# A change to a kernel

A Trainium2 kernel in raw Bass. Each change is traced through the code before it is run; then its result is given, and at the end why.

## The inputs

From the reference program:

~~~python
kernel_name = 'mk_sandwich_d1_jaxref_r4_c83c6a'
~~~

The reference program's inputs, by name, type and shape:

~~~text
L0_attn_x: float32 [1, 4096, 512]
L0_attn_A_log: float32 [512, 16]
L0_attn_D_skip: float32 [512]
L0_attn_W_x: float32 [512, 96]
L0_attn_W_dt: float32 [64, 512]
L0_attn_b_dt: float32 [512]
L0_ffn_gate_w: float32 [512, 8]
L0_ffn_w1: float32 [8, 512, 2048]
L0_ffn_b1: float32 [8, 2048]
L0_ffn_w2: float32 [8, 2048, 512]
L0_ffn_b2: float32 [8, 512]
L0_ffn_wd: float32 [8, 512, 32]
L0_ffn_wu: float32 [8, 32, 512]
L0_ffn_sw1: float32 [512, 2048]
L0_ffn_sb1: float32 [2048]
L0_ffn_sw2: float32 [2048, 512]
L0_ffn_sb2: float32 [512]
L0_ffn_swd: float32 [512, 32]
L0_ffn_swu: float32 [32, 512]
~~~

## The kernel

This version passes the check below. Parts that the changes do not touch are left out, as marked.

~~~python
from contextlib import ExitStack
import concourse.bass as bass
from concourse import mybir
F32 = mybir.dt.float32
F32R = mybir.dt.float32r
I32 = mybir.dt.int32
ALU = mybir.AluOpType
ACT = mybir.ActivationFunctionType
AXX = mybir.AxisListType.X
P = 128
T, D = 4096, 512
NS, RANK = 16, 64
DT = D // P
CH = 512
CT = CH // P
NCH = T // CH
NT = T // P
E, K = 8, 2
CAP = int(T * 1.25 / E)
SLOTS = K * CAP
FF, LR = 4 * D, 32
# ... lines 22 to 27 stand in the diff
    eng.wait_ge(sem, value)
def pass_gate(eng, sem, value, gate):
    after(eng, sem, value)
    eng.sem_inc(gate, 1)
def prepare(nc, sem, const, early, x, A_log, D_skip, W_x, W_dt, b_dt, dt_d, dtx_d, bc_d, xT_d):
    ident, A_neg, eps, Dg = const["ident"], const["A_neg"], const["eps"], const["Dg"]
# ... lines 34 to 36 left out
        def sb(name, shape, dt=F32):
            return ctx.enter_context(nc.sbuf_tensor(name, shape, dt))
        def ring(name, n, shape):
            return [sb(f"{name}{q}", shape) for q in range(n)]
# ... lines 41 to 46 left out
        st, mv = ring("st", 2, [P, CT, 6]), ring("mv", 2, [P, CT, 2])
        sd, rstd, nmr = sb("sd", [P, CT]), ring("rstd", 2, [P, CT]), ring("nmr", 2, [P, CT])
        xpT = ring("xpT", 2, [NX + 1, CH])
        u, w1, low, lg = (sb(n, [P, DT, CH]) for n in ("a_u", "a_w1", "a_low", "a_lg"))
        dt, dx = ring("a_dt", 2, [P, DT, CH]), ring("a_dx", 2, [P, DT, CH])
        psT = [ctx.enter_context(nc.psum_tensor(f"a_psT{q}", [P, CH], F32)) for q in range(2)]
# ... lines 53 to 59 left out
        s_st, s_mv, s_sd, s_neg, s_rs, s_nm = (
            sem(f"a_{n}") for n in ("stats", "meanvar", "var_eps", "minus_mean", "rstd", "nmr"))
        s_xn, s_xT, s_xnT, s_xp, s_xpT, s_z = (
            sem(f"a_{n}") for n in ("normed", "transposed", "xnT", "xp", "xpT", "z"))
# ... lines 64 to 67 left out
        block = ctx.enter_context(nc.Block("prepare"))
# ... lines 69 to 153 left out
            def norm(c):
                act.wait_ge(s_nm, c + 1)
                a, q = xn[c % XR], c % 2
                for t in range(CT):
                    nc.scalar.activation(a[:, t, :], a[:, t, :], ACT.Identity, bias=nmr[q][:, t:t + 1],
                                         scale=rstd[q][:, t:t + 1]).then_inc(s_xn, 1)
# ... lines 160 to 188 left out
            def stats(c):
                q = c % 2
                dve.wait_ge(s_xin[c % XR], (c // XR + 1) * 16)
                for t in range(CT):
                    v.bn_stats(st[q][:, t, :], xn[c % XR][:, t, :]).then_inc(s_st, 1)
                after(dve, s_nm, c - 1)
                dve.wait_ge(s_st, (c + 1) * CT)
                for t in range(CT):
                    v.bn_aggr(mv[q][:, t, :], st[q][:, t, :]).then_inc(s_mv, 1)
# ... lines 198 to 273 left out
    cols = slice(c * CH, (c + 1) * CH)
# ... lines 275 to 279 left out
NU = NS * DT
U_RING, PR_RING = 6, 5
U_LEAD = 5
J = FC + 1
BT = 4
FB = T // (BT * P) - 1
L3 = 3 * LR
# ... lines 287 to 301 left out
def mix(nc, sem, const, early, x, dt_d, dtx_d, bc_d, xT_d, w, ws_d, lgT_d, x1_d, xt_d, sh_d):
    ident, A_neg, mv1, Dg = const["ident"], const["A_neg"], const["mv_x1"], const["Dg"]
# ... lines 304 to 306 left out
    with ExitStack() as ctx:
        def sb(name, shape, dt=F32):
            return ctx.enter_context(nc.sbuf_tensor(name, shape, dt))
# ... lines 310 to 318 left out
        st, mv, st2 = sb("b_st", [P, CT, 6]), sb("b_mv", [P, CT, 2]), sb("b_st2", [P, CT, 6])
        sd, rstd, nmr = sb("b_sd", [P, CT]), sb("b_rstd", [P, CT]), sb("b_nmr", [P, CT])
# ... lines 321 to 323 left out
        Xh, Xl = sb("Xh", [P, DT, CH], F32R), sb("Xl", [P, DT, CH], F32R)
        hh, hl = sb("hhs", [P, HH_RING, CH], F32R), sb("hls", [P, HH_RING, CH], F32R)
        L1h, L1l = sb("sL1h", [P, DT, P], F32R), sb("sL1l", [P, DT, P], F32R)
        L2 = sb("sL2", [L3, D], F32R)
        g0, hh0 = sb("g0", [P, CH]), sb("b_low_h", [L3, CH], F32R)
        b1T, b2bc = sb("sb1T", [P, FC]), sb("sb2bc", [P, D])
        yst = two("ysh", [P, D]) + xn
        psA = [ctx.enter_context(nc.psum_tensor(f"b_psA{q}", [P, CH], F32)) for q in range(2)]
        psY = ctx.enter_context(nc.psum_tensor("b_psY", [P, CT, P], F32))
        psH = ctx.enter_context(nc.psum_tensor("b_psH", [P, CH], F32))
        psS = [ctx.enter_context(nc.psum_tensor(f"b_psS{t}", [P, D], F32)) for t in range(BT)]
        s_c0, s_half = sem("b_carry_zero"), sem("b_minus_half")
        s_dA, s_u, s_h, s_cd, s_pd, s_y, s_yc = (
            sem(f"b_{n}") for n in ("dA", "u", "h", "carry", "hC", "y_added", "pass_added"))
        s_ys, s_st, s_mv, s_sd, s_rs, s_nm, s_yn, s_st2, s_mv1, s_sd2, s_rs2, s_nm2 = (
            sem(f"b_{n}") for n in ("y_out", "stats", "meanvar", "var_eps", "rstd", "nmr", "normed", "stats2",
                                    "meanvar_x1", "var_eps2", "rstd2", "nmr2"))
        s_x1 = [sem(f"b_x1_{q}") for q in range(2)]
        s_neg, s_neg2 = sem("b_minus_mean"), sem("b_minus_mean2")
        s_out = sem("b_x1_stored")
# ... lines 344 to 347 left out
        s_mm1, s_ev, s_g, s_h0a, s_h0, s_hh, s_hl, s_mm2, s_yev = (
            sem(f"b_{n}") for n in ("hidden", "hidden_out", "gelu", "low_rank_hi", "low_rank_h", "h_hi", "h_lo", "mm2",
# ... lines 350 to 356 stand in the diff
        s_stat, s_pad, s_lhi, s_llo, s_l2 = (sem(f"b_{n}") for n in ("static_in", "pad", "low_hi", "low_lo", "low_up"))
        block = ctx.enter_context(nc.Block("mix"))
# ... lines 359 to 412 left out
            def rows(a, c, t):
                return a[c * CH + t * P:c * CH + (t + 1) * P, :]
# ... lines 415 to 473 left out
        def _(act):
# ... lines 475 to 492 left out
            def norm(c, t):
                act.wait_ge(s_nm, c + 1)
                nc.scalar.activation(ys[c % 2][:, t, :], ys[c % 2][:, t, :], ACT.Identity, bias=nmr[:, t:t + 1],
                                     scale=rstd[:, t:t + 1]).then_inc(s_yn, 1)
# ... lines 497 to 557 left out
            for g in range(END):
                s, n, c, k = g // NS, g % NS, g // NU, g % NU
                if g + 2 < UNITS:
# ... lines 561 to 566 stand in the diff
                    take(s - 1)
# ... lines 568 to 588 left out
        def _(dve):
# ... lines 590 to 599 left out
            def weigh(g):
                dve.wait_ge(s_h, g + 1)
                after(dve, s_y, g - PR_RING + 1)
                C_in(dve, g)
                nc.vector.tensor_tensor(pr[g % PR_RING][:, :], psA[g % 2][:, :], C_of(g), ALU.mult)\
                    .then_inc(s_pd, 1)
            def stats(c, t):
                dve.wait_ge(s_ys, (c + 1) * DT)
                nc.vector.bn_stats(st[:, t, :], ys[c % 2][:, t, :]).then_inc(s_st, 1)
# ... lines 609 to 625 left out
            def low_rank_lo(b):
                dve.wait_ge(s_h0a, b + 1)
                third = slice(2 * LR, L3)
                nc.vector.tensor_tensor(hh0[third, :], g0[third, :], hh0[third, :].bitcast(F32), ALU.subtract)\
# ... lines 630 to 641 stand in the diff
                nc.vector.tensor_tensor(L1l[:, :, 0:L3].rearrange("p a (g n) -> p a g n", g=3),
# ... lines 643 to 702 left out
            def residual(c, o):
                pool.wait_ge(s_yn, c * CT + o + 2)
                nc.gpsimd.dma_start(ys[c % 2][:, o:o + 2, :],
                                    x[c * CH + o * P:c * CH + (o + 2) * P, :].rearrange("(t p) d -> p t d", p=P),
                                    accum_op=ALU.add).then_inc(s_x1[o // 2], 16)
# ... lines 708 to 773 left out
            def add(g):
                s, n = g // NS, g % NS
                if n == 0:
                    after(pe, s_ys, s)
                pe.wait_ge(s_pd, g + 1)
                for t in range(CT):
                    last = nc.tensor.matmul(psY[:, t, :], pr[g % PR_RING][:, t * P:(t + 1) * P], ident[:, :],
                                            start=(n == 0 and t == 0), stop=False, is_transpose=True,
                                            skip_group_check=True)
                last.then_inc(s_y, 1)
# ... lines 784 to 845 left out
SB = T // (BT * P)
ST = SLOTS // P
EB = ((0, 2), (2, 4), (6, 4))
# ... lines 849 to 851 left out
FRONT = (2, 6, 10, 14)
# ... lines 853 to 899 stand in the diff
        psT = [ctx.enter_context(nc.psum_tensor(f"c_psT{q}", [P, DT, P], F32)) for q in range(2)]
        psY = [ctx.enter_context(nc.psum_tensor(f"c_psY{t}", [P, D], F32)) for t in range(BT)]
        s_raw = [sem(f"c_raw{q}") for q in range(RING)]
        s_pre = [sem(f"c_shared_w{k}") for k in range(len(GROUPS))]
# ... lines 904 to 910 stand in the diff
            sem(f"c_{n}") for n in ("b1_in", "b1_turned", "b1", "b2", "std", "rstd", "nmr"))
        s_norm, s_T, s_xhi, s_xlo = (sem(f"c_{n}") for n in ("normed", "turned", "x_hi", "x_lo"))
        s_mm1, s_gelu, s_hhi, s_hlo, s_mm2, s_yev = (
            sem(f"c_{n}") for n in ("hidden", "gelu", "h_hi", "h_lo", "mm2", "y_out"))
        s_lT, s_lP, s_lg = (sem(f"c_{n}") for n in ("logits_T", "logits_turned", "logits"))
        s_lin, s_lold = sem("c_old_logits_in"), sem("c_old_logits_turned")
        s_rc, s_v, s_ex, s_cum, s_rows, s_low, s_high, s_add, s_idx = (
            sem(f"c_{n}") for n in ("router_consts", "router_step", "router_exp", "cumulated",
                                    "rows", "low_one_hot", "high_one_hot", "slots_added", "expert_slots"))
        s_cf, s_st = sem("c_counts"), sem("c_slot_tokens")
        s_b1e = sem("c_b1_expert")
        g_sp, g_pool, g_pe, g_act, g_dve = (sem(f"c_gate_{n}") for n in ("sp", "pool", "pe", "act", "dve"))
        block = ctx.enter_context(nc.Block("experts"))
# ... lines 924 to 926 left out
        def shared(b):
            return dict(B=0, t0=0, th=0, n=BT, gathered=False, row=b * BT)
# ... lines 929 to 935 stand in the diff
            r = raw[w_ % RING]
# ... lines 937 to 957 left out
        def first_piece(s):
            return 0 if isinstance(s, int) and s == 0 else s * PIECES - 2 * FC
# ... lines 960 to 966 stand in the diff
                for w_ in pieces_of(j):
# ... lines 968 to 982 left out
            def row_out(b, t):
                q = t % 2
                sp.wait_ge(s_norm, t + 1)
                sp.dma_start(xt_d[bass.ds(b * (BT * P) + t * P, P), :], xrow[q][:, :]).then_inc(s_xts[q], 16)
            def rows(b):
# ... lines 988 to 1003 stand in the diff
            sp.dma_start(raw[1][0:FC, 0:P], w["sb1"].rearrange("(c p) -> c p", p=P)).then_inc(s_bin, 16)
            sp.dma_start(b2bc[:, :], w["sb2"].partition_broadcast(P)).then_inc(s_b2, 16)
            sp.dma_start(graw[:, :, :], w["gate"].rearrange("(a p) e -> p a e", p=P)).then_inc(s_gin, 16)
            for b in range(SB - 1):
                sp.dma_start(old_logits(b), lgT_d[:, b * BT * P:(b + 1) * BT * P]).then_inc(s_lin, 16)
            rows(SB - 1)
# ... lines 1010 to 1030 stand in the diff
            def convert(s, w_, used=None):
# ... lines 1032 to 1040 left out
            def normalise(b, t):
# ... lines 1042 to 1044 left out
                nc.scalar.activation(xrow[t % 2][:, :], xrow[t % 2][:, :], ACT.Identity,
                                     bias=nm1[:, bass.ds(col, 1)], scale=rs1[:, bass.ds(col, 1)]).then_inc(s_norm, 1)
            def x_hi(at, xb, used, t):
                act.wait_ge(s_T, at["t0"] + t + 1)
# ... lines 1049 to 1054 stand in the diff
                    act.wait_ge(s_mm1, G + j + 1)
                    after(act, s_hlo, G + j)
                    if j == 0:
                        nc.scalar.activation(h32[0:L3, 0:n * P], psH[0][0:L3, 0:n * P], ACT.Gelu).then_inc(s_gelu, 1)
                        if logits:
                            nc.scalar.copy(h32[L3:L3 + E, :], psH[0][L3:L3 + E, :]).then_inc(s_lT, 1)
                    else:
                        if logits and j == 1:
                            act.wait_ge(s_lP, at["B"] + 1)
                        nc.scalar.activation(h32[:, 0:n * P], psH[j % 2][:, 0:n * P], ACT.Gelu,
                                             bias=b1[:, j - 1:j]).then_inc(s_gelu, 1)
                    if nxt and j - 1 in FRONT and FRONT.index(j - 1) < nxt[0]["n"]:
# ... lines 1067 to 1072 stand in the diff
                    for j in range(J - TRAIL, J):
                        convert_chunk(wset, j, at)
            nc.scalar.activation(rs1[:, :], mv1[:, :, 1], ACT.Sqrt, bias=eps[:, :]).then_inc(s_sd, 1)
# ... lines 1076 to 1088 left out
            def exponentials():
# ... lines 1090 to 1095 stand in the diff
                def nxt(e_, k):
# ... lines 1097 to 1110 left out
        def _(pool):
            def lows(s, j):
                for w_ in pieces_of(j):
                    _, _, hi, lo, view = piece(SHARED_W, w_)
                    if w_ in (2, 3):
                        hi, view = lo, view[0:LR, :]
                    pool.wait_ge(s_whi, first_piece(s) + w_ + 1)
                    nc.gpsimd.tensor_tensor(lo, view, hi.bitcast(F32), ALU.subtract).then_inc(s_wlo, 1)
            def gather(e, k, t):
                at = expert(e, k)
                pass_gate(pool, s_T, at["t0"] + t - 1, g_pool)
                nc.gpsimd.indirect_dma_start(
                    out=xrow[t % 2][:, :], out_offset=None, in_=xt_d[:, :],
                    in_offset=bass.IndirectOffsetOnAxis(ap=idx[:, EB[k][0] + t:EB[k][0] + t + 1], axis=0),
# ... lines 1125 to 1135 stand in the diff
            pool.wait_ge(s_rc, 4 + E)
            nc.gpsimd.affine_select(out=U[:, :], in_=U[:, :], compare_op=ALU.is_gt, fill=0.0,
                                    base=0, pattern=[[1, P]], channel_multiplier=-1).then_inc(s_rc, 1)
# ... lines 1139 to 1151 left out
            for j in range(J):
# ... lines 1153 to 1172 stand in the diff
        @block.vector
        def _(dve):
            def x_lo(at, xb, t):
                dve.wait_ge(s_xhi, at["t0"] + t + 1)
# ... lines 1177 to 1183 stand in the diff
                    after(dve, s_mm2, G + j - 1 if j >= 2 else G)
                    dve.wait_ge(s_gelu, G + j + 1)
# ... lines 1186 to 1199 left out
                        nc.vector.tensor_copy(lg[:, at["row"]:at["row"] + BT, :],
                                              psH[0][:, 0:BT * E].rearrange("p (t e) -> p t e", e=E)).then_inc(s_lg, 1)
                    if nxt and j - 1 in FRONT and FRONT.index(j - 1) < nxt[0]["n"]:
                        x_lo(*nxt, FRONT.index(j - 1))
                    if extra and j in extra:
# ... lines 1205 to 1214 stand in the diff
                ins.then_inc(s_v, 1)
                dve.wait_ge(s_v, count[0])
# ... lines 1217 to 1258 left out
            def table_rows():
# ... lines 1260 to 1263 left out
                for k in range(K):
# ... lines 1265 to 1272 stand in the diff
                step(v.tensor_scalar(hl_i[:, 0, :, :], row_i, P.bit_length() - 1, None,
                                     ALU.logical_shift_right))
                step(v.tensor_scalar(hl_i[:, 1, :, :], row_i, P - 1, None, ALU.bitwise_and))
# ... lines 1276 to 1282 stand in the diff
                    k, t = g // NT, g % NT
                    after(dve, s_add, g - HOT + 1)
                    v.tensor_scalar(low1[g % HOT], count_f[:, :], hl_f[:, 1, k, t:t + 1], None, ALU.is_equal)\
                        .then_inc(s_low, 1)
# ... lines 1287 to 1295 stand in the diff
            nc.vector.scalar_tensor_tensor(nm1[:, :], mv1[:, :, 0], -1.0, rs1[:, :], ALU.mult, ALU.mult)\
                .then_inc(s_nm, 1)
# ... lines 1298 to 1300 left out
            for q in range(4):
# ... lines 1302 to 1319 stand in the diff
        @block.tensor
        def _(pe):
# ... lines 1322 to 1330 left out
            def products(out, pairs):
                n = 3 * len(pairs)
                i = 0
                for (ah, al), (bh, bl) in pairs:
                    for a, b in ((ah, bh), (ah, bl), (al, bh)):
                        last = nc.tensor.matmul(out, a, b, start=(i == 0), stop=(i == n - 1))
                        i += 1
                return last
            def run(at, xb, s, logits=False, nxt=None, extra=None):
# ... lines 1340 to 1342 left out
                def up(j):
# ... lines 1344 to 1353 left out
                    else:
# ... lines 1355 to 1362 stand in the diff
                        if logits:
                            pe.wait_ge(s_lg, 4)
                    pe.wait_ge(s_hlo, G + j + 1)
# ... lines 1366 to 1404 left out
            def cumulate():
# ... lines 1406 to 1408 left out
                nc.tensor.matmul(psT[0][:, :, :].rearrange("p a b -> p (a b)"), U[:, :], flat, start=True, stop=True)
# ... lines 1410 to 1420 stand in the diff
                run(expert(e, 0), X_OF[0], e + 1, nxt=expert(e, 1))
                run(expert(e, 1), X_OF[1], e + 1, nxt=expert(e, 2))
                run(expert(e, 2), X_OF[2], e + 1, nxt=None if last else expert(e + 1, 0))
# ... lines 1424 to 1534 stand in the diff
            swd="L0_ffn_swd", swu="L0_ffn_swu")
def program(nc, a, out):
    with ExitStack() as ctx:
        def sem(name):
            return ctx.enter_context(nc.semaphore(name))
        def dram(name, shape, dt=F32):
            return nc.dram_tensor(name, shape, dt).ap()
# ... lines 1542 to 1549 stand in the diff
            def tile(name, shape):
                return scans.enter_context(nc.sbuf_tensor(name, shape, F32))
# ... lines 1552 to 1557 left out
            def sem_kept(name):
                kept.append(nc.alloc_semaphore(name=name))
                return kept[-1]
            def sem_of_phase(name):
                own.append(nc.alloc_semaphore(name=name))
# ... lines 1563 to 1566 left out
            prepare(nc, sem_of_phase, const, early, a["x"], a["A_log"], a["D_skip"], a["W_x"], a["W_dt"], a["b_dt"],
                    dt_d, dtx_d, bc_d, xT_d)
# ... lines 1569 to 1581 stand in the diff
    from concourse.bass_utils import run_bass_kernel_spmd
# ... lines 1583 to 1591 left out
~~~

## The check

Each version is built for the chip and then run in the instruction-level simulator with its race detector on. The run must end, and the outputs must be finite and agree with the reference within bounds. A version can fail by a data race, a semaphore race, a deadlock, NaN or inf, wrong values, a read of memory that it has not written, or a refusal by the build. The simulator fills memory that was never written with NaN and refuses most reads of bytes that still belong to an earlier tile. The race detector takes semaphore waits and drains, with what follows from them, as order. Queue order serves between TensorE's matmuls and transposes, except in the row-tile case below; on another engine it does not order a compute instruction's write after an earlier compute instruction's read, whatever the distance. It also counts as data races, when nothing orders them, two engines on one PSUM bank and 32-partition quadrant, reads included; two matmuls from different row tiles of one tiling mode into one bank and quadrant; and two Pool instructions in which different Q7 cores both read or both write the same 16 partitions, the cores being counted from each operand's start partition. A wait on an engine's compute instruction covers its earlier compute instructions. Most reads of SBUF or PSUM bytes last written under another tensor's name are refused, padding included.

## Change 1, to the kernel above

~~~diff
--- before.py
+++ after.py
@@ -22,6 +22,7 @@
 FC = FF // P
 EPS = 1e-5
 TG, NG = 2, NS // 2
+SHARE = 0.2
 def after(eng, sem, value):
     if isinstance(value, int) and value <= 0:
         return
@@ -350,7 +351,7 @@
                                     "shared_out"))
         s_lgs = sem("b_logits_stored")
         s_sh = [sem(f"b_sh_stored{t}") for t in range(BT)]
-        s_bias = sem("b_biases_in")
+        s_bias, s_b02 = sem("b_biases_in"), sem("b_bias_scaled")
         s_wr = [sem(f"b_raw_w_in{k}") for k in range(4)]
         s_wh, s_wl = sem("b_w_hi"), sem("b_w_lo")
         s_whs, s_wls = ([sem(f"b_w_{n}_stored{q}") for q in range(2)] for n in ("hi", "lo"))
@@ -561,6 +562,9 @@
                     decay(g + 2)
                 if g == 6:
                     static_hi()
+                if g == NU:
+                    act.wait_ge(s_bias, 32)
+                    nc.scalar.mul(b2bc[:, :], b2bc[:, :], SHARE).then_inc(s_b02, 1)
                 if g % SPLIT == 2 and g // SPLIT < FC:
                     split_hi(g // SPLIT)
                 if n == 0 and 0 < s <= PASSES:
@@ -630,12 +634,13 @@
                     .then_inc(s_h0, 1)
             def shared_out(b, t):
                 dve.wait_ge(s_mm2, (b + 1) * J)
-                dve.wait_ge(s_bias, 32)
+                dve.wait_ge(s_b02, 1)
                 after(dve, s_sh[t], b * 16)
                 if t >= 2:
                     dve.wait_ge(s_T, min(b + 2, FB) * BT)
                     dve.wait_ge(s_xt[t - 2], min(b + 2, FB) * (BT // 2) * 16)
-                nc.vector.tensor_tensor(yst[t][:, :], psS[t][:, :], b2bc[:, :], ALU.add).then_inc(s_yev, 1)
+                nc.vector.scalar_tensor_tensor(yst[t][:, :], psS[t][:, :], SHARE, b2bc[:, :], ALU.mult, ALU.add)\
+                    .then_inc(s_yev, 1)
             def static_lo():
                 dve.wait_ge(s_stat, 5 * 16)
                 dve.wait_ge(s_lhi, 3)
@@ -853,47 +858,56 @@
 HOT = 4
 PICKED = 4 + 6 * K
 TRAIL = 2
-def experts(nc, sem, const, w, ws_d, lgT_d, x1_d, xt_d, sh_d, y_d):
+Y_TILE = ((0, 1), (2, 3, 0, 1), (2, 3, 0, 1))
+Y_TURN = ((0, 0), (0, 0, 1, 1), (1, 1, 2, 2))
+Y_USES = (3, 3, 2, 2)
+WEIGH_AT = (4, 6, 8, 10)
+def experts(nc, sem, const, w, ws_d, lgT_d, x1_d, xt_d, acc_d, w_d):
     ident, eps, mv1 = const["ident"], const["eps"], const["mv_x1"]
-    wgt, row_g, lg = const["wgt"], const["row_g"], const["lg"]
+    wgt = const["wgt"]
     with ExitStack() as ctx:
         def sb(name, shape, dt=F32, where=ctx):
             return where.enter_context(nc.sbuf_tensor(name, shape, dt))
         W1h, W1l = sb("W1h", [P, FC, DT, P], F32R), sb("W1l", [P, FC, DT, P], F32R)
         W2h, W2l = sb("W2h", [P, FC, D], F32R), sb("W2l", [P, FC, D], F32R)
-        L1h, L1l = sb("L1h", [P, DT, P], F32R), sb("L1l", [P, DT, P], F32R)
+        L1h, L1l = sb("L1h", [P, DT, L3 + E], F32R), sb("L1l", [P, DT, L3 + E], F32R)
         L2 = sb("L2", [L3, D], F32R)
-        X = [(sb(f"X{n}h", [P, DT, r], F32R), sb(f"X{n}l", [P, DT, r], F32R)) for n, r in (("a", 512), ("b", 512))]
+        Xb = (sb("Xbh", [P, DT, 512], F32R), sb("Xbl", [P, DT, 512], F32R))
         h32 = sb("h32", [P, 512])
         hh = [sb(f"hh{q}", [P, 512], F32R) for q in range(2)]
         hl = [sb(f"hl{q}", [P, 512], F32R) for q in range(2)]
         raw = [sb(f"raw{q}", [P, 512]) for q in range(RING)]
         xrow = [sb(f"xrow{q}", [P, D]) for q in range(2)]
-        yst = [sb(f"yst{q}", [P, D]) for q in range(2)]
+        yst = [sb(f"yst{q}", [P, D]) for q in range(4)]
         b2bc = sb("b2bc", [P, D])
         b1T = sb("b1T", [P, (E + 1) * FC])
         b1e = sb("b1e", [P, FC])
-        graw = sb("graw", [P, DT, E])
-        rs1, nm1 = sb("rs1", [P, NT]), sb("nm1", [P, NT])
-        slot_tok = sb("slot_tok", [P, E * ST])
-        idx = sb("idx", [P, ST], I32)
+        slot_g, slot_s = sb("slot_g", [P, E * ST]), sb("slot_s", [P, E * ST])
+        idx, sidx = sb("idx", [P, ST], I32), sb("sidx", [P, ST], I32)
+        wsl = sb("slot_weights", [P, ST])
         rt = ExitStack()
         OH = sb("OH", [P, K, NT, E], F32, rt)
         RA = sb("RA", [P, K, NT, E], F32, rt)
         RB = sb("RB", [P, K, NT, E], F32, rt)
         U, ones = sb("U", [P, P], F32, rt), sb("ones", [P, P], F32, rt)
+        lg = sb("lg", [P, NT, E], F32, rt)
+        graw = sb("graw", [P, DT, E], F32, rt)
+        rs1, nm1 = sb("rs1", [P, NT], F32, rt), sb("nm1", [P, NT], F32, rt)
         m8, r8, w8 = sb("m8", [P, NT], F32, rt), sb("r8", [P, NT], F32, rt), sb("w8", [P, E], F32, rt)
         mx, pos = sb("mx", [P, K, NT], F32, rt), sb("pos", [P, K, NT], F32, rt)
         tok, tok_f = sb("tok", [P, NT], I32, rt), sb("tok_f", [P, NT], F32, rt)
+        spare = sb("spare", [P, E * ST], F32, rt)
         count_i = RA[:, :, :, :].rearrange("p k t e -> p (k t e)").bitcast(I32)[:, 0:P]
         count_f = U
+        weight_rows = ones[0:K * NT, :]
         late = RB[:, 1, :, :].rearrange("p t e -> p (t e)").bitcast(I32)
         row_i = late[:, 0:K * NT].rearrange("p (k t) -> p k t", k=K)
         hl_i = late[:, K * NT:3 * K * NT].rearrange("p (h k t) -> p h k t", h=2, k=K)
         hl_f = RA[:, :, :, :].rearrange("p k t e -> p (k t e)")[:, 0:2 * K * NT]\
             .rearrange("p (h k t) -> p h k t", h=2, k=K)
         rt.close()
-        X.append((sb("Xch", [P, DT, 256], F32R), sb("Xcl", [P, DT, 256], F32R)))
+        Xa = (sb("Xah", [P, DT, 512], F32R), sb("Xal", [P, DT, 512], F32R))
+        X = (Xa, Xb, (sb("Xch", [P, DT, 256], F32R), sb("Xcl", [P, DT, 256], F32R)))
         low1 = [xrow[0][:, k * P:(k + 1) * P] for k in range(HOT)]
         high1 = [xrow[1][:, k * P:k * P + E * ST] for k in range(HOT)]
         psH = [ctx.enter_context(nc.psum_tensor(f"c_psH{q}", [P, 512], F32)) for q in range(2)]
@@ -904,7 +918,10 @@
         s_xrow = [sem(f"c_xrow{q}") for q in range(2)]
         s_xg = [sem(f"c_gathered{q}") for q in range(2)]
         s_xts = [sem(f"c_xt_stored{q}") for q in range(2)]
-        s_yst = [sem(f"c_y_stored{q}") for q in range(2)]
+        s_yst = [sem(f"c_y_added{q}") for q in range(4)]
+        s_wg = [sem(f"c_weights_gathered{k}") for k in range(len(EB))]
+        s_wT, s_wTc, s_wst, s_b2w = (sem(f"c_{n}") for n in ("weights_turned", "weights_rows", "weights_stored", "b2_weighed"))
+        s_spare, s_slots, s_sidx = (sem(f"c_{n}") for n in ("spare_rows", "slot_rows", "scatter_rows"))
         s_whi, s_wlo, s_pad, s_gin, s_ghi, s_glo = (
             sem(f"c_{n}") for n in ("weights_hi", "weights_lo", "pad", "gate_in", "gate_hi", "gate_lo"))
         s_bin, s_bt, s_b1, s_b2, s_sd, s_rs, s_nm = (
@@ -929,7 +946,7 @@
         def expert(e, k):
             o, n = EB[k]
             return dict(B=e * 3 + 1 + k, t0=e * ST + BT + o, th=e * (ST // 2) + (BT + o) // 2, n=n,
-                        gathered=True)
+                        gathered=True, e=e, k=k)
         X_OF = (2, 0, 1)
         def piece(wset, w_):
             W1, W2, WD, WU = wset
@@ -960,7 +977,11 @@
         def first_round(s):
             return 0 if isinstance(s, int) and s == 0 else s * (PIECES // RING) - 2 * FC // RING
         SHARED_W = (w["sw1"], w["sw2"], w["swd"], w["swu"])
-        y_v = y_d.rearrange("(e j p) d -> e p j d", e=E, j=ST)
+        def added(e, i):
+            return (1 + e * Y_USES[i]) * 16
+        def y_free(e, k, t):
+            i = Y_TILE[k][t]
+            return i, (1 + e * Y_USES[i] + Y_TURN[k][t]) * 16
         @block.sync
         def _(sp):
             def load_chunk(s, wset, j):
@@ -988,16 +1009,8 @@
                 for t in range(BT):
                     row_in(b, t)
                     row_out(b, t)
-            def store(at, dest):
-                for t in range(at["n"]):
-                    pass_gate(sp, s_yev, at["t0"] + t + 1, g_sp)
-                    sp.dma_start(dest(t), yst[t % 2][:, :]).then_inc(s_yst[t % 2], 16)
-            def store_shared(b):
-                store(shared(b), lambda t: sh_d[bass.ds(b * (BT * P) + t * P, P), :])
-            def store_expert(e, k):
-                store(expert(e, k), lambda t: y_v[bass.ds(e, 1), :, EB[k][0] + t, :].rearrange("o p d -> (o p) d"))
             def bias2(e, at):
-                pass_gate(sp, s_yev, at["t0"], g_sp)
+                pass_gate(sp, s_b2w, at["t0"], g_sp)
                 sp.dma_start(b2bc[:, :], w["b2"][bass.ds(e, 1), :].rearrange("o d -> (o d)").partition_broadcast(P))\
                     .then_inc(s_b2, 16)
             sp.dma_start(raw[0][:, 0:P], w["b1"].rearrange("e (c p) -> (e c) p", p=P)).then_inc(s_bin, 16)
@@ -1010,21 +1023,13 @@
             sp.wait_ge(s_bt, 2)
             load_chunk(0, SHARED_W, 0)
             load_pieces(1, weights_of(0))
-            store_shared(SB - 1)
             bias2(0, expert(0, 0))
-            store_expert(0, 0)
-            store_expert(0, 1)
-            def steady(e):
+            with sp.Fori(1, E) as e:
                 load_pieces(e + 1, weights_of(e))
-                store_expert(e - 1, 2)
                 bias2(e, expert(e, 0))
-                store_expert(e, 0)
-                store_expert(e, 1)
-            with sp.Fori(1, E) as e:
-                steady(e)
-            store_expert(E - 1, 2)
+            for i in range(4):
+                sp.wait_ge(s_yst[i], added(E, i))
             for q in range(2):
-                sp.wait_ge(s_yst[q], (BT + E * ST) // 2 * 16)
                 sp.wait_ge(s_xts[q], BT // 2 * 16)
         @block.scalar
         def _(act):
@@ -1049,6 +1054,18 @@
                 if used is not None:
                     after(act, s_mm1, used)
                 nc.scalar.copy(X[xb][0][:, :, t * P:(t + 1) * P], psT[t % 2][:, :, :]).then_inc(s_xhi, 1)
+            def weigh_bias(at, t):
+                if at["gathered"]:
+                    e, k = at["e"], at["k"]
+                    i, free = y_free(e, k, t)
+                    pass_gate(act, s_b2, (e + 2) * 16, g_act)
+                    pass_gate(act, s_wg[k], (e + 1) * EB[k][1] * 16, g_act)
+                    pass_gate(act, s_yst[i], free, g_act)
+                    scale = wsl[:, EB[k][0] + t:EB[k][0] + t + 1]
+                else:
+                    i, scale = t, SHARE
+                    act.wait_ge(s_b2, 16)
+                nc.scalar.mul(yst[i][:, :], b2bc[:, :], scale).then_inc(s_b2w, 1)
             def run(at, b1, logits=False, nxt=None, wset=None, extra=None):
                 G, n = at["B"] * J, at["n"]
                 for j in range(J):
@@ -1067,6 +1084,8 @@
                         x_hi(*nxt, FRONT.index(j - 1))
                     if extra and j in extra:
                         extra[j]()
+                    if j in WEIGH_AT and WEIGH_AT.index(j) < n:
+                        weigh_bias(at, WEIGH_AT.index(j))
                     if wset is not None and j >= TRAIL:
                         convert_chunk(wset, j - TRAIL, at)
                 if wset is not None:
@@ -1090,6 +1109,13 @@
                 act.wait_ge(s_v, 2)
                 nc.scalar.activation(lg[:, :, :], lg[:, :, :], ACT.Exp).then_inc(s_ex, 1)
             run(shared(SB - 1), b1T[:, E * FC:], logits=True, wset=1, extra={2: exponentials})
+            act.wait_ge(s_wT, 1)
+            nc.scalar.copy(weight_rows, psT[1][0:K * NT, 0, :]).then_inc(s_wTc, 1)
+            act.wait_ge(s_wTc, 1)
+            for k in range(K):
+                act.dma_start(w_d[k].rearrange("(r p) o -> r (p o)", p=P), weight_rows[k * NT:(k + 1) * NT, :])\
+                    .then_inc(s_wst, 16)
+            act.wait_ge(s_wst, K * 16)
             for t in range(EB[0][1]):
                 x_hi(expert(0, 0), X_OF[0], None, t)
             def expert_blocks(e, last=False):
@@ -1125,11 +1151,43 @@
                     bounds_check=T - 1).then_inc(s_xg[t % 2], 16)
             def slots(e):
                 pass_gate(pool, s_idx, e + 1, g_pool)
+            def store_shared(b):
+                for t in range(BT):
+                    pool.wait_ge(s_yev, t + 1)
+                    nc.gpsimd.dma_start(acc_d[(b * BT + t) * P:(b * BT + t + 1) * P, :], yst[t][:, :])\
+                        .then_inc(s_yst[t], 16)
+            def gathers(e, k, ts):
+                for t in ts:
+                    gather(e, k, t)
+            def gather_weights(e, k):
+                o, n = EB[k]
+                pass_gate(pool, s_yev, expert(e - 1, k)["t0"] + n, g_pool)
+                for t in range(n):
+                    nc.gpsimd.indirect_dma_start(
+                        out=wsl[:, o + t:o + t + 1], out_offset=None, in_=w_d[(o + t) * P // CAP][:, :],
+                        in_offset=bass.IndirectOffsetOnAxis(ap=idx[:, o + t:o + t + 1], axis=0),
+                        bounds_check=T - 1).then_inc(s_wg[k], 16)
+            def scatter(e, k):
+                at = expert(e, k)
+                if k == 0:
+                    pass_gate(pool, s_sidx, e + 1, g_pool)
+                    for i in range(4):
+                        pass_gate(pool, s_yst[i], added(e, i), g_pool)
+                for t in range(EB[k][1]):
+                    i = Y_TILE[k][t]
+                    pass_gate(pool, s_yev, at["t0"] + t + 1, g_pool)
+                    nc.gpsimd.indirect_dma_start(
+                        out=acc_d[:, :],
+                        out_offset=bass.IndirectOffsetOnAxis(ap=sidx[:, EB[k][0] + t:EB[k][0] + t + 1], axis=0),
+                        in_=yst[i][:, :], in_offset=None, bounds_check=T + SLOTS - 1,
+                        compute_op=ALU.add).then_inc(s_yst[i], 16)
             nc.gpsimd.memzero(L1h[:, :, :]).then_inc(s_pad, 1)
             nc.gpsimd.memzero(L1l[:, :, :]).then_inc(s_pad, 1)
             nc.gpsimd.memset(U[:, :], 1.0).then_inc(s_rc, 1)
             nc.gpsimd.memset(ones[:, :], 1.0).then_inc(s_rc, 1)
-            nc.gpsimd.iota(tok[:, :], [[P, NT]], base=0, channel_multiplier=1).then_inc(s_rc, 1)
+            nc.gpsimd.iota(tok[:, :], [[P, NT]], base=1, channel_multiplier=1).then_inc(s_rc, 1)
+            nc.gpsimd.iota(spare[:, :].bitcast(I32), [[0, E], [P, ST]], base=T + 1, channel_multiplier=1)\
+                .then_inc(s_spare, 1)
             nc.gpsimd.iota(count_i, [[1, P]], base=0, channel_multiplier=0).then_inc(s_rc, 1)
             for e in range(E):
                 nc.gpsimd.memset(w8[:, e:e + 1], float(E - e)).then_inc(s_rc, 1)
@@ -1153,20 +1211,31 @@
                 lows(1, j)
             for q in range(2):
                 pool.wait_ge(s_xts[q], BT // 2 * 16)
+            store_shared(SB - 1)
             slots(0)
-            for t in range(EB[0][1]):
-                gather(0, 0, t)
+            gathers(0, 0, range(2))
+            pool.wait_ge(s_wst, K * 16)
+            gather_weights(0, 0)
+            gathers(0, 1, range(4))
+            gather_weights(0, 1)
             def steady(e, last=False):
-                for k in (1, 2):
-                    for t in range(EB[k][1]):
-                        gather(e, k, t)
-                if last:
-                    return
-                slots(e + 1)
-                for t in range(EB[0][1]):
-                    gather(e + 1, 0, t)
-                for j in range(J):
-                    lows(e + 2, j)
+                gathers(e, 2, range(2))
+                scatter(e, 0)
+                gathers(e, 2, range(2, 4))
+                gather_weights(e, 2)
+                if not last:
+                    slots(e + 1)
+                    gathers(e + 1, 0, range(2))
+                    gather_weights(e + 1, 0)
+                scatter(e, 1)
+                if not last:
+                    for j in range(J):
+                        lows(e + 2, j)
+                    gathers(e + 1, 1, range(2))
+                scatter(e, 2)
+                if not last:
+                    gathers(e + 1, 1, range(2, 4))
+                    gather_weights(e + 1, 1)
             with pool.Fori(0, E - 1) as e:
                 steady(e)
             steady(E - 1, last=True)
@@ -1177,7 +1246,7 @@
                 cols = slice(t * P, (t + 1) * P)
                 nc.vector.tensor_tensor(X[xb][1][:, :, cols], psT[t % 2][:, :, :], X[xb][0][:, :, cols].bitcast(F32),
                                         ALU.subtract).then_inc(s_xlo, 1)
-            def run(at, bias_count, logits=False, nxt=None, extra=None):
+            def run(at, logits=False, nxt=None, extra=None):
                 G, n = at["B"] * J, at["n"]
                 for j in range(J):
                     a = (slice(0, P), slice(0, n * P))
@@ -1205,10 +1274,13 @@
                         for part in extra[j]:
                             part()
                 dve.wait_ge(s_mm2, G + J)
-                dve.wait_ge(s_b2, bias_count)
                 for t in range(n):
-                    after(dve, s_yst[t % 2], (at["th"] + t // 2) * 16)
-                    nc.vector.tensor_tensor(yst[t % 2][:, :], psY[t][:, :], b2bc[:, :], ALU.add).then_inc(s_yev, 1)
+                    dve.wait_ge(s_b2w, at["t0"] + t + 1)
+                    i, scale = t, SHARE
+                    if at["gathered"]:
+                        i, scale = Y_TILE[at["k"]][t], wsl[:, EB[at["k"]][0] + t:EB[at["k"]][0] + t + 1]
+                    nc.vector.scalar_tensor_tensor(yst[i][:, :], psY[t][:, :], scale, yst[i][:, :], ALU.mult, ALU.add)\
+                        .then_inc(s_yev, 1)
             count = [0]
             def step(ins):
                 count[0] += 1
@@ -1265,8 +1337,6 @@
                     step(v.tensor_scalar(row[:, k, :], mx[:, k, :], -float(SLOTS), float(E * SLOTS + k * CAP),
                                          ALU.mult, ALU.add))
                 step(v.tensor_tensor(row, row, pos[:, :, :], ALU.add))
-                step(v.tensor_tensor(far, row, keep, ALU.mult))
-                step(v.tensor_copy(row_g[:, :, :], far))
                 step(v.tensor_scalar(far, keep, -float(E * SLOTS), float(E * SLOTS), ALU.mult, ALU.add))
                 step(v.tensor_tensor(far, far, row, ALU.add))
                 step(v.tensor_copy(row_i, far))
@@ -1276,7 +1346,13 @@
                 v.tensor_copy(hl_f[:, :, :, :], hl_i[:, :, :, :]).then_inc(s_rows, 1)
             def expert_slots(e):
                 pass_gate(dve, s_T, expert(e, 0)["t0"], g_dve)
-                v.tensor_copy(idx[:, :], slot_tok[:, bass.ds(e * ST, ST)]).then_inc(s_idx, 1)
+                if not (isinstance(e, int) and e == 0):
+                    pass_gate(dve, s_wg[2], e * EB[2][1] * 16, g_dve)
+                v.tensor_copy(idx[:, :], slot_g[:, bass.ds(e * ST, ST)]).then_inc(s_idx, 1)
+            def scatter_rows(e):
+                for i in range(4):
+                    pass_gate(dve, s_yst[i], added(e, i), g_dve)
+                v.tensor_copy(sidx[:, :], slot_s[:, bass.ds(e * ST, ST)]).then_inc(s_sidx, 1)
             def find_slots():
                 dve.wait_ge(s_rows, 1)
                 for g in range(K * NT):
@@ -1287,9 +1363,18 @@
                     v.tensor_scalar(high1[g % HOT], count_f[:, 0:E * ST], hl_f[:, 0, k, t:t + 1], tok_f[:, t:t + 1],
                                     ALU.is_equal, ALU.mult).then_inc(s_high, 1)
                 dve.wait_ge(s_add, K * NT)
-                v.tensor_copy(slot_tok[:, :], psT[0][:, 0, 0:E * ST]).then_inc(s_st, 1)
+                v.tensor_copy(slot_s[:, :], psT[0][:, 0, 0:E * ST]).then_inc(s_st, 1)
                 dve.wait_ge(s_st, 1)
+                v.tensor_scalar(slot_g[:, :], slot_s[:, :], -1.0, 0.0, ALU.add, ALU.max).then_inc(s_st, 1)
+                dve.wait_ge(s_st, 2)
                 expert_slots(0)
+                dve.wait_ge(s_spare, 1)
+                v.tensor_copy(spare[:, :], spare[:, :].bitcast(I32)).then_inc(s_slots, 1)
+                dve.wait_ge(s_slots, 1)
+                v.scalar_tensor_tensor(spare[:, :], slot_s[:, :], 0.0, spare[:, :], ALU.is_equal, ALU.mult).then_inc(s_slots, 1)
+                dve.wait_ge(s_slots, 2)
+                v.scalar_tensor_tensor(slot_s[:, :], slot_s[:, :], -1.0, spare[:, :], ALU.add, ALU.add).then_inc(s_slots, 1)
+                dve.wait_ge(s_slots, 3)
             dve.wait_ge(s_sd, 1)
             nc.vector.reciprocal(rs1[:, :], rs1[:, :]).then_inc(s_rs, 1)
             dve.wait_ge(s_rs, 1)
@@ -1302,18 +1387,18 @@
                 n = len(range(q, SB - 1, 4))
                 nc.vector.tensor_copy(lg[:, :, :].rearrange("p (i q t) e -> p q i (t e)", q=4, t=BT)[:, q, 0:n, :],
                                       psY[q][:, 0:n * BT * E].rearrange("p (i x) -> p i x", i=n)).then_inc(s_lg, 1)
-            run(shared(SB - 1), 16, logits=True, extra={
+            run(shared(SB - 1), logits=True, extra={
                 1: (less_max,), 4: (probabilities,), 5: (lambda: pick(0),), 6: (lambda: pick(1),),
                 9: (totals, lambda: sums(0)), 10: (lambda: sums(1),), 11: (places,), 12: (table_rows,)})
             find_slots()
             for t in range(EB[0][1]):
                 x_lo(expert(0, 0), X_OF[0], t)
             def expert_blocks(e, last=False):
-                run(expert(e, 0), (e + 2) * 16, nxt=(expert(e, 1), X_OF[1]))
-                run(expert(e, 1), (e + 2) * 16, nxt=(expert(e, 2), X_OF[2]))
+                run(expert(e, 0), nxt=(expert(e, 1), X_OF[1]), extra={12: (lambda: scatter_rows(e),)})
+                run(expert(e, 1), nxt=(expert(e, 2), X_OF[2]))
                 if not last:
                     expert_slots(e + 1)
-                run(expert(e, 2), (e + 2) * 16, nxt=None if last else (expert(e + 1, 0), X_OF[0]))
+                run(expert(e, 2), nxt=None if last else (expert(e + 1, 0), X_OF[0]))
             with dve.Fori(0, E - 1) as e:
                 expert_blocks(e)
             expert_blocks(E - 1, last=True)
@@ -1355,8 +1440,9 @@
                         wh, wl = W1h[:, j - 1, :, :], W1l[:, j - 1, :, :]
                     if logits and j == 2:
                         pe.wait_ge(s_lg, 5)
-                    products(psH[j % 2][:, cols], [((wh[:, d, :], wl[:, d, :]), (Xh[:, d, cols], Xl[:, d, cols]))
-                                                   for d in range(DT)]).then_inc(s_mm1, 1)
+                    out = psH[j % 2][0:L3 + E if j == 0 else P, cols]
+                    products(out, [((wh[:, d, :], wl[:, d, :]), (Xh[:, d, cols], Xl[:, d, cols]))
+                                   for d in range(DT)]).then_inc(s_mm1, 1)
                 def down(j):
                     if j == 0:
                         after(pe, s_yev, at["t0"])
@@ -1410,11 +1496,15 @@
                 nc.tensor.matmul(psT[1][:, :, :].rearrange("p a b -> p (a b)"), ones[:, :], flat,
                                  start=True, stop=True).then_inc(s_cum, 1)
             run(shared(SB - 1), 1, 0, logits=True, extra={8: cumulate})
+            pe.wait_ge(s_rows, 1)
+            nc.tensor.transpose(psT[1][0:K * NT, 0, :], wgt[:, :, :].rearrange("p k t -> p (k t)"), ident[:, :])\
+                .then_inc(s_wT, 1)
             for g in range(K * NT):
                 pe.wait_ge(s_low, g + 1)
                 pe.wait_ge(s_high, g + 1)
                 nc.tensor.matmul(psT[0][:, 0, 0:E * ST], low1[g % HOT], high1[g % HOT],
                                  start=(g == 0), stop=(g == K * NT - 1)).then_inc(s_add, 1)
+            pe.wait_ge(s_wTc, 1)
             for t in range(EB[0][1]):
                 turn(expert(0, 0), t)
             def expert_blocks(e, last=False):
@@ -1424,111 +1514,70 @@
             with pe.Fori(0, E - 1) as e:
                 expert_blocks(e)
             expert_blocks(E - 1, last=True)
-def combine(nc, sem, const, x1_d, sh_d, y_d, out):
-    wgt, row_g, eps = const["wgt"], const["row_g"], const["eps"]
-    N, G = 6, 2
+def tail(nc, sem, const, x1_d, acc_d, out):
+    eps = const["eps"]
+    G = 2
     NG = NT // G
     with ExitStack() as ctx:
-        def ring(name, *shape):
-            return [ctx.enter_context(nc.sbuf_tensor(f"d_{name}{q}", [P, G, *shape], F32)) for q in range(N)]
-        y0, y1, shr, x1r = ring("y0", D), ring("y1", D), ring("sh", D), ring("x1", D)
-        st, mv, sd, rs, nm = ring("st", 6), ring("mv", 2), ring("sd"), ring("rs"), ring("nm")
-        s_g0, s_g1, s_l, s_o = ([sem(f"d_{n}{q}") for q in range(N)]
-                                for n in ("first_gathered", "second_gathered", "loaded", "stored"))
-        s_a, s_b, s_c, s_st, s_mv, s_sd, s_rs, s_nm, s_n, s_x = (
-            sem(f"d_{n}") for n in ("w0y0", "w1y1", "sum", "stats", "meanvar", "std", "rstd", "nmr", "normed", "x2"))
-        block = ctx.enter_context(nc.Block("combine"))
+        def tiles(name, *shape):
+            return [ctx.enter_context(nc.sbuf_tensor(f"d_{name}{g}", [P, G, *shape], F32)) for g in range(NG)]
+        y, x1r = tiles("y", D), tiles("x1", D)
+        st, mv, sd, rs, nm = tiles("st", 6), tiles("mv", 2), tiles("sd"), tiles("rs"), tiles("nm")
+        s_y, s_x1 = ([sem(f"d_{n}{g}") for g in range(NG)] for n in ("sum_in", "x1_in"))
+        s_out = sem("d_stored")
+        s_st, s_mv, s_sd, s_rs, s_nm, s_n, s_x = (
+            sem(f"d_{n}") for n in ("stats", "meanvar", "std", "rstd", "nmr", "normed", "x2"))
+        block = ctx.enter_context(nc.Block("tail"))
+        def rows(a, g):
+            return a[g * G * P:(g + 1) * G * P, :].rearrange("(t p) d -> p t d", p=P)
         @block.sync
         def _(sp):
-            def rows(a, g):
-                return a[g * G * P:(g + 1) * G * P, :].rearrange("(t p) d -> p t d", p=P)
-            def store(g):
-                sp.wait_ge(s_x, (g + 1) * G)
-                sp.dma_start(rows(out, g), y0[g % N][:, :, :]).then_inc(s_o[g % N], 16)
             for g in range(NG):
-                q = g % N
-                after(sp, s_x, (g - N + 1) * G)
-                sp.dma_start(shr[q][:, :, :], rows(sh_d, g)).then_inc(s_l[q], 16)
-                sp.dma_start(x1r[q][:, :, :], rows(x1_d, g)).then_inc(s_l[q], 16)
-                if g >= N - 2:
-                    store(g - N + 2)
-            for g in range(NG - N + 2, NG):
-                store(g)
-            for q in range(N):
-                sp.wait_ge(s_o[q], len(range(q, NG, N)) * 16)
+                sp.dma_start(y[g][:, :, :], rows(acc_d, g)).then_inc(s_y[g], 16)
+                sp.dma_start(x1r[g][:, :, :], rows(x1_d, g)).then_inc(s_x1[g], 16)
         @block.gpsimd
         def _(pool):
             for g in range(NG):
-                q = g % N
-                after(pool, s_o[q], g // N * 16)
-                for k, (dst, s_g) in enumerate(((y0, s_g0), (y1, s_g1))):
-                    for t in range(G):
-                        nc.gpsimd.indirect_dma_start(
-                            out=dst[q][:, t, :], out_offset=None, in_=y_d[:, :],
-                            in_offset=bass.IndirectOffsetOnAxis(ap=row_g[:, k, g * G + t:g * G + t + 1], axis=0),
-                            bounds_check=E * SLOTS - 1).then_inc(s_g[q], 16)
+                pool.wait_ge(s_x, (g + 1) * G)
+                pool.dma_start(rows(out, g), y[g][:, :, :]).then_inc(s_out, 16)
+            pool.wait_ge(s_out, NG * 16)
         @block.scalar
         def _(act):
-            def weigh(g):
-                q = g % N
-                act.wait_ge(s_g0[q], (g // N + 1) * G * 16)
-                for t in range(G):
-                    nc.scalar.mul(y0[q][:, t, :], y0[q][:, t, :], wgt[:, 0, g * G + t:g * G + t + 1]).then_inc(s_a, 1)
-            def norm(g):
-                q = g % N
+            for g in range(NG):
                 act.wait_ge(s_mv, (g + 1) * G)
-                nc.scalar.activation(sd[q][:, :], mv[q][:, :, 1], ACT.Sqrt, bias=eps[:, :]).then_inc(s_sd, 1)
+                nc.scalar.activation(sd[g][:, :], mv[g][:, :, 1], ACT.Sqrt, bias=eps[:, :]).then_inc(s_sd, 1)
                 act.wait_ge(s_nm, g + 1)
                 for t in range(G):
-                    nc.scalar.activation(y0[q][:, t, :], y0[q][:, t, :], ACT.Identity, bias=nm[q][:, t:t + 1],
-                                         scale=rs[q][:, t:t + 1]).then_inc(s_n, 1)
-            for g in range(NG):
-                weigh(g)
-                if g >= 1:
-                    norm(g - 1)
-            norm(NG - 1)
+                    nc.scalar.activation(y[g][:, t, :], y[g][:, t, :], ACT.Identity, bias=nm[g][:, t:t + 1],
+                                         scale=rs[g][:, t:t + 1]).then_inc(s_n, 1)
         @block.vector
         def _(dve):
             v = nc.vector
-            def add(g):
-                q = g % N
-                dve.wait_ge(s_g1[q], (g // N + 1) * G * 16)
+            def stats(g):
+                dve.wait_ge(s_y[g], 16)
                 for t in range(G):
-                    dve.wait_ge(s_a, g * G + t + 1)
-                    v.scalar_tensor_tensor(y0[q][:, t, :], y1[q][:, t, :], wgt[:, 1, g * G + t:g * G + t + 1],
-                                           y0[q][:, t, :], ALU.mult, ALU.add).then_inc(s_b, 1)
-                dve.wait_ge(s_l[q], (g // N + 1) * 32)
-                for t in range(G):
-                    dve.wait_ge(s_b, g * G + t + 1)
-                    v.scalar_tensor_tensor(y0[q][:, t, :], shr[q][:, t, :], 0.2, y0[q][:, t, :], ALU.mult, ALU.add)\
-                        .then_inc(s_c, 1)
-                for t in range(G):
-                    dve.wait_ge(s_c, g * G + t + 1)
-                    v.bn_stats(st[q][:, t, :], y0[q][:, t, :]).then_inc(s_st, 1)
+                    v.bn_stats(st[g][:, t, :], y[g][:, t, :]).then_inc(s_st, 1)
                 for t in range(G):
                     dve.wait_ge(s_st, g * G + t + 1)
-                    v.bn_aggr(mv[q][:, t, :], st[q][:, t, :]).then_inc(s_mv, 1)
+                    v.bn_aggr(mv[g][:, t, :], st[g][:, t, :]).then_inc(s_mv, 1)
             def scale(g):
-                q = g % N
                 dve.wait_ge(s_sd, g + 1)
-                v.reciprocal(rs[q][:, :], sd[q][:, :]).then_inc(s_rs, 1)
+                v.reciprocal(rs[g][:, :], sd[g][:, :]).then_inc(s_rs, 1)
                 dve.wait_ge(s_rs, g + 1)
-                v.scalar_tensor_tensor(nm[q][:, :], mv[q][:, :, 0], -1.0, rs[q][:, :], ALU.mult, ALU.mult)\
+                v.scalar_tensor_tensor(nm[g][:, :], mv[g][:, :, 0], -1.0, rs[g][:, :], ALU.mult, ALU.mult)\
                     .then_inc(s_nm, 1)
             def residual(g):
-                q = g % N
+                dve.wait_ge(s_x1[g], 16)
                 for t in range(G):
                     dve.wait_ge(s_n, g * G + t + 1)
-                    v.tensor_tensor(y0[q][:, t, :], y0[q][:, t, :], x1r[q][:, t, :], ALU.add).then_inc(s_x, 1)
-            for g in range(NG):
-                add(g)
-                if g >= 1:
+                    v.tensor_tensor(y[g][:, t, :], y[g][:, t, :], x1r[g][:, t, :], ALU.add).then_inc(s_x, 1)
+            for g in range(NG + 2):
+                if g < NG:
+                    stats(g)
+                if 1 <= g <= NG:
                     scale(g - 1)
                 if g >= 2:
                     residual(g - 2)
-            scale(NG - 1)
-            residual(NG - 2)
-            residual(NG - 1)
 _INS = dict(x="L0_attn_x", A_log="L0_attn_A_log", D_skip="L0_attn_D_skip", W_x="L0_attn_W_x", W_dt="L0_attn_W_dt",
             b_dt="L0_attn_b_dt", gate="L0_ffn_gate_w", w1="L0_ffn_w1", b1="L0_ffn_b1", w2="L0_ffn_w2", b2="L0_ffn_b2",
             wd="L0_ffn_wd", wu="L0_ffn_wu", sw1="L0_ffn_sw1", sb1="L0_ffn_sb1", sw2="L0_ffn_sw2", sb2="L0_ffn_sb2",
@@ -1542,8 +1591,8 @@
         dt_d, dtx_d = dram("dt_d", (DT, P, T)), dram("dtx_d", (DT, P, T))
         bc_d, xT_d = dram("bc_d", (2 * NS, T)), dram("xT_d", (DT, P, T))
         ws_d, lgT_d = dram("ws_d", (2 * FC, P, 2, D)), dram("lgT_d", (E, T))
-        x1_d, xt_d, sh_d = dram("x1_d", (T, D)), dram("xt_d", (T, D)), dram("sh_d", (T, D))
-        y_d = dram("y_d", (E * SLOTS, D))
+        x1_d, xt_d, acc_d = dram("x1_d", (T, D)), dram("xt_d", (T, D)), dram("acc_d", (T + SLOTS, D))
+        w_d = [dram(f"w{k}_d", (T, 1)) for k in range(K)]
         const = {n: ctx.enter_context(nc.sbuf_tensor(n, s, d)) for n, s, d in (
             ("ident", [P, P], F32), ("eps", [P, 1], F32), ("mv_x1", [P, NT, 2], F32))}
         with ExitStack() as scans:
@@ -1569,13 +1618,12 @@
             nc.clear_and_free_semaphores(own)
             nc.all_engine_barrier()
             own = []
-            mix(nc, sem_of_phase, const, early, a["x"], dt_d, dtx_d, bc_d, xT_d, a, ws_d, lgT_d, x1_d, xt_d, sh_d)
+            mix(nc, sem_of_phase, const, early, a["x"], dt_d, dtx_d, bc_d, xT_d, a, ws_d, lgT_d, x1_d, xt_d, acc_d)
             nc.clear_and_free_semaphores(own + kept)
             nc.all_engine_barrier()
-        for n, s, d in (("wgt", [P, K, NT], F32), ("row_g", [P, K, NT], I32), ("lg", [P, NT, E], F32)):
-            const[n] = ctx.enter_context(nc.sbuf_tensor(n, s, d))
-        experts(nc, sem, const, a, ws_d, lgT_d, x1_d, xt_d, sh_d, y_d)
-        combine(nc, sem, const, x1_d, sh_d, y_d, out)
+        const["wgt"] = ctx.enter_context(nc.sbuf_tensor("wgt", [P, K, NT], F32))
+        experts(nc, sem, const, a, ws_d, lgT_d, x1_d, xt_d, acc_d, w_d)
+        tail(nc, sem, const, x1_d, acc_d, out)
 def kernel(**inputs):
     import numpy as np
     import concourse.bacc as bacc
~~~

### Trace

1. The hunks in order.
- mix: `SHARE`, `s_b02`, an ACT scaling of `b2bc` at `g == NU`, and `shared_out` now computes 0.2·psS + b2bc.
- experts, storage: four `yst` tiles, narrower `L1h/L1l`, `Xa` and `Xc` over the closed `rt` region, and new `slot_g`, `slot_s`, `sidx`, `wsl`, `spare`, `weight_rows`.
- experts, SP: stores removed, and `bias2` gated on `s_b2w`.
- experts, ACT: `weigh_bias`, and the weight rows stored to `w_d`.
- experts, Pool: `store_shared`, weight gathers, and accumulating scatters into `acc_d`; `tok` has base 1.
- experts, DVE and PE: new evacuation, `scatter_rows`, spare row numbers, a transpose into `psT[1]`, and 104 output rows at j = 0.
- `combine` becomes `tail`; `acc_d` is (T+SLOTS, D), and `w_d` is two (T, 1) tensors.

2. mix. ACT waits `s_bias` 32, scales in place and increments `s_b02`; DVE waits for 1. Could DVE reach `shared_out(0)` so early that ACT never gets to g = 64? `shared_out` already needs `s_mm2`, fed by ACT work of later units, and the printed ACT branch depends on no DVE evacuation. This closes.

3. Tile arithmetic. CAP = 640, SLOTS = 1280, ST = 10, E·ST = 80. Tiles 0 and 1 serve k0 t0/t1, k1 t2/t3 and k2 t2/t3, three uses; tiles 2 and 3 serve k1 and k2 t0/t1, two uses. This equals `Y_USES`. For e = 0, tile 0 is free at 16, 32 and 48; for e = 3 at 160, 176 and 192; at the end `added(8, 0)` = 400 = 16·(1+24). Each use waits for the previous DMA's full count, so two in-flight DMAs never share a `s_yst` semaphore.

4. Does the Pool order deadlock? For e = 0, `gathers(0,2,0..1)` needs turns made in run(0,0). `scatter(0,0)` needs `s_sidx` from DVE at j = 12, which waits only for the four shared stores. `gathers(0,2,2..3)` then needs turns of run(0,1). `gather_weights(0,2)` follows, and DVE's `expert_slots(1)` waits for its 64. `scatter(0,1)` comes before `lows`, so ACT's k2 bias tiles can be freed while it converts. A middle trip repeats this, and e = 7 skips the next expert. No cycle appears.

5. `idx`, `wsl` and `sidx` lifetimes. Weight gathers 0 and 1 are waited by ACT before `s_b2w`, which DVE waits; gather 2 is waited directly before `idx` is overwritten. `gather_weights(e,k)` waits for the earlier expert's `s_yev`, after both readers of `wsl`. For e = 0 the limits are -4, 0 and 4; the last is met by the shared evacuation. `scatter_rows` waits for every earlier scatter. These close.

6. Region reuse. Bytes of `rt`: OH, RA and RB 6144; U and ones to 7168; lg 8192; graw, rs1 and nm1 8576; the small ones to 9632; spare to 9952. `Xah` covers 0 to 8192, `Xal` 8192 to 16384, and `Xc` lies beyond. Can `Xc` at t = 0 overwrite `spare` while DVE still uses it? No overlap under this allocation order. `Xal` is written by DVE after `s_slots` 3. `Xah` is written by ACT after the gather chain from `s_idx`, past the last reads of U and RA. The `ones` rows are read by ACT's DMA, which ACT waits for at 32.

7. Weight transposition. PE waits `s_rows` and writes `psT[1][0:64, 0, :]`; the PE order puts it after `cumulate`. ACT waits `s_wT`, copies, and PE waits `s_wTc` before the first turns. Row k·32+t, column p is token t·128+p, which the `w_d` view keeps. Tiles 0 to 4 use `w_d[0]` and 5 to 9 use `w_d[1]`, matching `(o + t) * P // CAP`.

8. Operands. The new DVE evacuation has one PSUM tensor, one SBUF tensor and a [P, 1] scalar; the Trainium skill's PSUM page allows one PSUM tensor input. Cast-free accumulating DMAs are issued from Pool, as the skill's DMA page requires. `tail` has 16 groups with their own tiles and load semaphores: 131072 bytes for the large ones, after the experts are closed. Each stage waits on the previous one.

9. Duplicate scatter rows. The DMA page demands unique indices and no concurrent access to the same bytes by an accumulate. Within one expert a token appears at most once, since its two choices differ. Empty slots get T + j·128 + p: slot_s = 0 gives -1 + (T+1+j·128+p), all distinct and at most 5375 = T+SLOTS-1. Between experts the spare rows repeat, but `scatter(e,0)` waits for all four `added(e,i)`. Actual rows do not collide; whether a detector sees only the whole `acc_d[:, :]` is not shown.

10. Who first writes rows 4096 to 5375 of `acc_d`? mix stores shared blocks to the first T rows, and `store_shared(SB-1)` writes rows up to 4095. No printed line writes a spare row before `compute_op=ALU.add` names it. Are spare rows really named? 4096 tokens over 8 experts give a mean of 512 against 640 slots per choice, so 8·1280 = 10240 slots hold at most 8192 assignments and at least 2048 remain empty. Each sends an addition to a spare row. The DMA page says the accumulate reads its destination and writes later, so the first such add reads bytes never written.

11. Does that reach the output? `tail` reads `rows(acc_d, g)` only to row 4095, and gathers read `xt_d` and `w_d`. The bad contents stay in spare rows. The output itself would be right; the failure rests on the read of unwritten DRAM being checked.

12. Forecast. Semaphores, tile turns and region reuse hold as printed. The met-first risk is the accumulate into unwritten spare rows, certain on every schedule under the stated rule; the unordered scatters to disjoint rows within one expert rank below it. If unwritten DRAM destinations are not checked, the version passes.

Verdict before the run: it reads memory that it has not written, or goes out of bounds (chance of passing: 50 in 100).

### Result

The version passed the check. It also gave the right result on a Trainium2 chip.

## Why change 1 passed

A near version failed with a data race:

~~~text
PsumBankConflict: PSUM bank conflict (core 0): PE WRITE(c_psT0) and the earlier DVE READ(c_psT0) both use PSUM bank 2, partitions 0-31, and nothing orders them: the earlier instruction is DVE instruction #1564 and engine PE is only synchronized with DVE instructions through #1561.
[cut]
~~~

From that version to this one (the hunks that bear on the fault; 5 others are left out):

~~~diff
--- before.py
+++ after.py
@@ -1362,14 +1364,15 @@
                                     ALU.is_equal, ALU.mult).then_inc(s_high, 1)
                 dve.wait_ge(s_add, K * NT)
-                found = psT[0][:, 0, 0:E * ST]
-                v.tensor_scalar(slot_g[:, :], found, -1.0, 0.0, ALU.add, ALU.max).then_inc(s_st, 1)
+                v.tensor_copy(slot_s[:, :], psT[0][:, 0, 0:E * ST]).then_inc(s_st, 1)
                 dve.wait_ge(s_st, 1)
+                v.tensor_scalar(slot_g[:, :], slot_s[:, :], -1.0, 0.0, ALU.add, ALU.max).then_inc(s_st, 1)
+                dve.wait_ge(s_st, 2)
                 expert_slots(0)
                 dve.wait_ge(s_spare, 1)
                 v.tensor_copy(spare[:, :], spare[:, :].bitcast(I32)).then_inc(s_slots, 1)
                 dve.wait_ge(s_slots, 1)
-                v.scalar_tensor_tensor(spare[:, :], found, 0.0, spare[:, :], ALU.is_equal, ALU.mult).then_inc(s_slots, 1)
+                v.scalar_tensor_tensor(spare[:, :], slot_s[:, :], 0.0, spare[:, :], ALU.is_equal, ALU.mult).then_inc(s_slots, 1)
                 dve.wait_ge(s_slots, 2)
-                v.scalar_tensor_tensor(slot_s[:, :], found, -1.0, spare[:, :], ALU.add, ALU.add).then_inc(s_slots, 1)
+                v.scalar_tensor_tensor(slot_s[:, :], slot_s[:, :], -1.0, spare[:, :], ALU.add, ALU.add).then_inc(s_slots, 1)
                 dve.wait_ge(s_slots, 3)
             dve.wait_ge(s_sd, 1)
~~~

The place most easily broken is bank use of `psT[0]` in `find_slots`. PE fills it with the one-hot products, DVE reads it, and PE then writes it again in the first turns of `expert(0, 0)`.

PE's only printed path back to DVE there runs through `s_idx`: `expert_slots(0)` increments it, Pool's `slots(0)` waits for it, the gathers follow, and the turns need the gathered rows (their wait is left out). That path covers DVE instructions up to the `idx` copy and none after it.

The passing version reads the bank once, before that copy: `v.tensor_copy(slot_s[:, :], psT[0][:, 0, 0:E * ST])`, then waits `s_st` 1 and 2. The later steps read `slot_s` in SBUF.

The near version kept `found = psT[0][:, 0, 0:E * ST]` and read it twice more after `expert_slots(0)`. The message has PE synchronized through #1561 and the read at #1564. Likely #1561 is the `idx` copy and #1564 the last read of `found`, three DVE compute instructions later.

The deciding rule is the message's bank conflict; the Trainium skill's PSUM page likewise forbids two engines on one bank and quadrant at once.

The spare rows of `acc_d` took additions, and the run refused nothing. `tail` reads only rows 0 to 4095.

The trace in hindsight. Step 12 and the verdict went wrong. Step 10 says the first add "reads bytes never written", which agrees with the DMA page and the printed lines; step 12 ranks a failure from it as "certain on every schedule". The row arithmetic is right: 10240 slots, at most 8192 assignments, spare rows 4096 to 5375. What was assumed is that the check refuses the destination read of an accumulating DMA into unwritten DRAM. Step 11 already showed that those rows reach no output: `tail` loads `rows(acc_d, g)` for 16 groups of 256 rows. The pass shows only that this access was not refused, not why.

No step visited DVE's read of `psT[0]` in `find_slots`. Step 7 followed only `psT[1]`, and step 6 only SBUF. Listing each reader of `psT[0]` and comparing it with the increment of `s_idx` would have shown the single early read and the chain to PE, before the run.

Step 9 left open whether the scatters within one expert would be flagged; the pass shows that they were not. Step 1 places `Xc` over the closed `rt` region; by the sums of step 6 only `Xa` lies there, and `Xc` starts beyond it. The byte sums, tile turns and semaphore values of the other steps recount correctly.

To carry over. When DVE work is added after the increment that lets PE reuse a PSUM bank, check that every read of that bank in it stands before that increment, reads an SBUF copy, or is covered by a later DVE increment that PE waits for before it writes the bank.
